# Layer-normalised causal attention and ternary feed-forward block with residual sum

A Trainium2 kernel in raw Bass, and a series of changes to it. Each change is traced through the code, then its result is given.

The kernel is written as one instruction stream per engine, and each stream walks the same list `ORDER`, which `schedule` lays out when the kernel is built. The tensor engine fills PSUM banks in rotation: three in `vbank`, emptied by the Vector engine, and two pairs in `abank`, emptied mostly by the Scalar engine. The counts `v_full`, `v_free`, `a_full` and `a_free` order most of the fills and reads. Tokens are normalised by quarters of 512, turned into query, key and value rows, and attended in eight chunks (`c`), each a batch, a group of four heads and a 512-token half. SP and Scalar queues load the inputs under one semaphore per group of loads, Pool clears buffers and does side work, and SP stores the sums of `y_sb`.

## The inputs

The reference program's inputs, by name, type and shape:

~~~text
L0_attn_x: float32 [2, 1024, 128]
L0_attn_Wq: float32 [24, 128]
L0_attn_Wk: float32 [24, 128]
L0_attn_Wv: float32 [128, 128]
L0_attn_Wo: float32 [128, 128]
L0_attn_scale: float32 []
L0_ffn_fast_b: float32 [16, 16]
L0_ffn_w_fc: float32 [512, 128]
L0_ffn_w_proj: float32 [128, 512]
L0_ffn_u: float32 [512, 16]
L0_ffn_v: float32 [16, 128]
L0_ffn_gate: float32 []
~~~

## The kernel

This version passes the check below. Parts that the changes do not touch are left out, as marked.

~~~python
import concourse.bass as bass
from concourse import mybir
from contextlib import ExitStack
import numpy as np
B, T, C, H = 2, 1024, 128, 8
HD = C // H
HID, RANK = 512, 16
P = 128
NT = B * T // P
TPB = T // P
HG = 4
G = H // HG
CH = 512
NCH = T // CH
TPC = CH // P
NC = B * G * NCH
HC = HID // P
FP = HC // 2
NPART = 3
NQ = 3 * H
MROW = 3 * NPART * NPART
NEG = -1.0e30
LN_EPS = 1e-05
MIN_SCALE = 1e-05
PSLOTS = 5
TICK, WARM = 3.41, 1.275
VB, AB = 3, 2
CID, CMASK = 0, P
CDIR = 2 * P
CONE = CDIR + NQ
C16 = CONE + 2
HID16, HMASK16, HSEL16 = 0, P, 2 * P
HEND = HSEL16 + 8 * P
CEND = C16 + HEND // 2
# ... lines 35 to 59 left out
CHUNKS = [(0, 0, 0), (0, 1, 0), (0, 0, 1), (0, 1, 1), (1, 0, 1), (1, 1, 1), (1, 0, 0), (1, 1, 0)]
def coords(c):
    return CHUNKS[c]
def quarter(b, chunk):
    return b * NCH + chunk
def closing(q):
    return max(c for c in range(NC) if quarter(coords(c)[0], coords(c)[2]) == q)
def max_units(c):
    chunk = coords(c)[2]
    first = TPC * chunk
    groups = [(0, [(first + n, 0, CH)]) for n in range(TPC)] if chunk else []
    groups += [(chunk, [(first, 0, P), (first + 1, P, 2 * P)])]
    groups += [(chunk, [(first + n, 0, (n + 1) * P)]) for n in range(2, TPC)]
    return [(half, pair, tiles) for half, tiles in groups for pair in range(HG // 2)]
def steps(c):
    chunk = coords(c)[2]
    out = []
    for j in range(TPC * (chunk + 1)):
        first = max(0, P * (j - TPC * chunk))
        out.append((j, first, CH - first))
    return out
def diagonal(c, step):
    return steps(c)[step][0] >= TPC * coords(c)[2]
STEP0 = [sum(len(steps(k)) for k in range(c)) for c in range(NC + 1)]
QUARTERS = B * NCH
LAST = quarter(coords(NC - 1)[0], coords(NC - 1)[2])
LAST_ST = ("st", NC - 1, len(steps(NC - 1)) - 1, 1)
STEPS = [(c, n) for c in range(NC) for n in range(len(steps(c)))]
CLOSED = sorted(range(QUARTERS), key=closing)
def spec(item):
# ... lines 90 to 152 left out
    if kind == "st":
# ... lines 154 to 156 left out
        if n >= PSLOTS:
            deps.append(("pv",) + STEPS[n - PSLOTS])
        return cols / 2400 + 0.003, "a", "act", \
            0.075 + 2 * cols / 1200 + (1.3 if item[1:] == (0, 0, 0) else 0), deps
    if kind == "pv":
        deps = [("st", c, item[2], 1)] + [("v", quarter(b, k)) for k in range(chunk + 1)]
        if item[2] == 0 and c >= 1:
            deps.append(("ocopy", c - 1))
        return 4 * steps(c)[item[2]][2] / 2400 + 0.02, None, None, 0, deps
    if kind == "ocopy":
        return 0, None, "act", 0.5, [("pv", c, len(steps(c)) - 1)] + ([("oT", c - 2)] if c >= 2 else [])
    assert kind == "oT"
    return 0.43, "v", "dve", 0.65, [("ocopy", c)] + ([("oT", c - 1)] if c else [])
IDLE = {("weights", "wqk"): 12, ("xT", 0): 7, ("qk", 0): 2, ("sel", 0, 0): 6}
SWITCH, ISSUE = 0.09, 0.05
PASSED = {'maxima': 0.66, 'scores': 0.8, 'values': -13.11, 'first': 1.35, 'second': 0.76, 'norms': -0.39, 'tokens': -8.52, 'later': 0.87, 'hidden': 1.25,
          'project': 1.1, 'maxima_T': 0.53, 'sums': 0.97, 'outs': 1.12}
LEADS = {'maxima': 0.36, 'later': 1.2, 'hidden': 0.53}
def schedule():
    maxima, scores, sums, outs = [], [], [], []
    for c in range(NC):
        maxima += [("max", c, u) for u in range(len(max_units(c)))] + [("top", c), ("prep", c)]
        for n in range(len(steps(c))):
            scores += [("st", c, n, 0), ("st", c, n, 1)]
        sums += [("pv", c, n) for n in range(len(steps(c)))] + [("ocopy", c)]
        outs.append(("oT", c))
        q = quarter(coords(c)[0], coords(c)[2])
        if c == closing(q):
            outs += [("oB", q)] + [("y", q, half) for half in range(2)]
    begun = [("y0", LAST, n) for n in range(TPC)]
    sums = sums[:-2] + [begun[0]] + sums[-2:] + [begun[1], outs[-4], begun[2], outs[-3], begun[3]] + outs[-2:]
    outs = outs[:-4]
    def prologue(q):
        return [("xT", q), ("qk", q), ("mid", q), ("low", q)] + [("sel", q, g) for g in range(G)] + [("v", q)]
# ... lines 191 to 207 left out
    def slots(item):
        return 2 if item[0] == "max" else 1
    def begins(item):
        kind = item[0]
        mode = {"max": "row", "st": "row", "pv": "column"}.get(kind, "full")
        pair = max_units(item[1])[item[2]][1] if kind == "max" else item[3] if kind == "st" else None
        groups = list(range(HG)) if pair is None else [2 * pair, 2 * pair + 1]
        at = max([array["next"]] + [array["ends"][h] for h in groups])
        if mode != array["mode"]:
            at = max(array["ends"]) + SWITCH
        return at, mode, groups
# ... lines 219 to 231 left out
    def run(at, work):
        while work > 1e-9:
            while at >= tick[0] + TICK:
                tick[:] = tick[0] + TICK, 0.0, tick[1] >= WARM
            slow = 1 if tick[2] else 2
            part = min(work, (tick[0] + TICK - at) / slow)
            tick[1] += part
            at += part * slow
            work -= part
        return at
# ... lines 242 to 274 left out
    def late(name):
        ahead = left["scores"] / works["scores"] - left[name] / works[name]
        return PASSED[name] + (20.0 if name in LEADS and ahead > LEADS[name] else 0.0)
# ... lines 278 to 289 left out
ORDER = schedule()
VEC_UNITS = [y for x in ORDER if spec(x)[1] == "v" for y in ([x + (0,), x + (1,)] if x[0] == "max" else [x])]
ACT_UNITS = [x for x in ORDER if spec(x)[1] == "a"]
VEC_AT = {x: n for n, x in enumerate(VEC_UNITS)}
ACT_AT = {x: n for n, x in enumerate(ACT_UNITS)}
SEL_AT = {x: n for n, x in enumerate(x for x in ORDER if x[0] == "sel")}
def build(nc, x, Wq, Wk, Wv, Wo, scale, fast_b, w_fc, w_proj, u, v, gate, consts, out):
    f32, bf16 = mybir.dt.float32, mybir.dt.bfloat16
    ALU, ACT, AX = mybir.AluOpType, mybir.ActivationFunctionType, mybir.AxisListType
    ctx = ExitStack()
    with ctx:
        def sb(name, shape, dt=f32):
            return ctx.enter_context(nc.sbuf_tensor(name, shape, dt))
        def ps(name, shape):
            return ctx.enter_context(nc.psum_tensor(name, shape, f32))
        def sem(name):
            return ctx.enter_context(nc.semaphore(name))
# ... lines 307 to 333 left out
        V = sb("V", [P, NT, H, 32])
# ... lines 335 to 363 left out
        def _(sp):
            xv = x.rearrange("b (n p) c -> p (b n) c", p=P)
            ov = out.rearrange("b (n p) c -> p (b n) c", p=P)
            def load_tokens(q):
                sp.dma_start(x_sb[:, TPC * q:TPC * (q + 1), :], xv[:, TPC * q:TPC * (q + 1), :]).then_inc(ld_x[q], 16)
            load_tokens(0)
            sp.dma_start(k_sb[:, CID:CID + P], consts[:, CID:CID + P]).then_inc(ld_id, 16)
            sp.dma_start(k_sb[:, CDIR:C16], consts[:, CDIR:C16]).then_inc(ld_k, 16)
            sp.dma_start(k_sb[:, C16:CEND], consts[:, C16:CEND]).then_inc(ld_16, 16)
            sp.dma_start(wfc_sb[:, :, :], w_fc.rearrange("(j p) c -> p j c", p=P)).then_inc(ld_fc, 16)
            load_tokens(1)
            sp.dma_start(mask_row[:, CH - P:CH], consts[:, CMASK:CMASK + P]).then_inc(ld_mask, 16)
            sp.dma_start(Wv_sb[:, :], Wv).then_inc(ld_vo, 16)
            sp.dma_start(Wo_sb[:, :], Wo).then_inc(ld_vo, 16)
# ... lines 378 to 384 left out
            for item in ORDER:
                if item[0] == "y":
                    if item[1] != LAST:
                        sp.wait_ge(v_free, VEC_AT[item] + 1)
                    else:
                        sp.wait_ge(last_summed, item[2] + 1)
                    t0 = item[1] * TPC + item[2] * TPC // 2
                    sp.dma_start(ov[:, t0:t0 + TPC // 2, :], y_sb[:, t0:t0 + TPC // 2, :]).then_inc(stored, 16)
            sp.wait_ge(stored, 16 * B * NCH * 2)
        @block.gpsimd
        def _(pool):
            chain = [0]
            def link(ins):
                chain[0] += 1
                ins.then_inc(pool_chain, 1)
                pool.wait_ge(pool_chain, chain[0])
            nc.gpsimd.memset(mask_row[:, 0:CH - P], 0.0).then_inc(mask_zero, 1)
            nc.gpsimd.memset(res[:, :, :], 0.0).then_inc(res_zero, 1)
            nc.gpsimd.memset(part_hm[:, :].bitcast(f32), 0.0).then_inc(parts_zero, 1)
            nc.gpsimd.memset(V[:, :, :, HD:32], 1.0).then_inc(ones_ready, 1)
            nc.gpsimd.memset(M16[:, :, :, :, :].rearrange("p s n h r -> p (s n h r)").bitcast(f32), 0.0
                             ).then_inc(m_zero, 1)
            pool.wait_ge(m_zero, 1)
            wp = wpj_sb[:, :].rearrange("p (j c) -> p j c", j=HC)
            ternaries = ((wfc_sb[:, :, :], fc_sc[:, 0, :, None].to_broadcast([P, HC, C]), fc_signs, w1_ready),
                         (wp, pj_sc[:, 0:1, None].to_broadcast([P, HC, C]), pj_signs, w2_ready))
            for item in ORDER:
                if item[0] == "ternary":
                    w, sc, signs, ready = ternaries[item[1]]
                    pool.wait_ge(signs, 2)
                    above, below = tern[:, item[1], 0, :, :], tern[:, item[1], 1, :, :]
                    link(nc.gpsimd.tensor_tensor(above, above, below, ALU.subtract))
                    link(nc.gpsimd.tensor_tensor(below, above, w, ALU.subtract))
                    link(nc.gpsimd.tensor_tensor(below, below, w, ALU.add))
                    nc.gpsimd.tensor_tensor(w, below, sc, ALU.mult).then_inc(ready, 1)
                elif item[0] == "xn" and item[1]:
                    q = item[1]
                    pool.wait_ge(rstd_ready, 2)
                    for n in range(TPC * q, TPC * (q + 1)):
                        last = nc.gpsimd.tensor_scalar(xn[:, n, :], x_sb[:, n, :], mv[:, n, 0:1], rstd[:, n:n + 1],
                                                       ALU.subtract, ALU.mult)
                    last.then_inc(xn_ready, 1)
                elif item[0] == "low" and item[1]:
                    q = item[1]
                    cols = slice(q * CH, (q + 1) * CH)
                    pool.wait_ge(mid_ready, q + 1)
                    nc.gpsimd.tensor_tensor(part_lo[:, cols], res[:, q % 2, :], part_hm[:, cols],
                                            ALU.subtract).then_inc(lo_ready, 1)
                elif item[0] == "square":
                    f = item[1]
                    q, j = f // FP, 2 * (f % FP)
                    r = r2[:, j:j + 2, q * CH:(q + 1) * CH]
                    pool.wait_ge(a_free, ACT_AT[("ffn", f)] + 1)
                    nc.gpsimd.tensor_tensor(r, r, r, ALU.mult).then_inc(r2_ready, 1)
                elif item[0] == "prep":
                    c = item[1]
                    s = c % 2
                    pool.wait_ge(maxima_ready, c + 1)
                    if c >= 2:
                        pool.wait_ge(v_full, VEC_AT[("maxT", c - 2)] + 1)
                    neg = nmax[:, s, :, :]
                    m = [M16[:, s, :, :, MROW + k] for k in range(NPART)]
                    link(nc.gpsimd.tensor_copy(m[0], neg))
                    link(nc.gpsimd.tensor_tensor(nres[:, :, :], neg, m[0], ALU.subtract))
                    link(nc.gpsimd.tensor_copy(m[1], nres[:, :, :]))
                    nc.gpsimd.tensor_tensor(m[2], nres[:, :, :], m[1], ALU.subtract).then_inc(prep_ready, 1)
                    pool.wait_ge(prep_ready, c + 1)
        @block.vector
        def _(dve):
            chain = [0]
            def link(ins):
                chain[0] += 1
                ins.then_inc(dve_chain, 1)
                dve.wait_ge(dve_chain, chain[0])
            def filled(unit):
                dve.wait_ge(v_full, VEC_AT[unit] + 1)
                return vbank[VEC_AT[unit] % VB]
            for item in ORDER:
                kind = item[0]
                if kind == "var":
                    q = item[1]
                    dve.wait_ge(ld_x[q], 16)
                    for n in range(TPC * q, TPC * (q + 1)):
                        last = nc.vector.bn_stats(stats[:, n, :], x_sb[:, n, :])
                    link(last)
                    for n in range(TPC * q, TPC * (q + 1)):
                        last = nc.vector.bn_aggr(mv[:, n, :], stats[:, n, :])
                    link(last)
                    s = slice(TPC * q, TPC * (q + 1))
                    nc.vector.tensor_scalar(var[:, s], mv[:, s, 1], LN_EPS, None, ALU.add).then_inc(var_ready, 1)
                elif kind == "mix":
                    dve.wait_ge(ld_qk, 48)
                    dve.wait_ge(ld_id, 16)
                    dve.wait_ge(ld_k, 16)
                    nc.vector.scalar_tensor_tensor(out=mix[:, :], in0=k_sb[0:NQ, CID:CID + NQ],
                                                   scalar=scale_c[:, 0:1], in1=k_sb[0:NQ, CDIR:CDIR + NQ],
                                                   op0=ALU.mult, op1=ALU.add).then_inc(mix_ready, 1)
                elif kind == "rstd":
                    part = item[1]
                    s = slice(0, TPC) if part == 0 else slice(TPC, NT)
                    dve.wait_ge(std_ready, part + 1)
                    link(nc.vector.reciprocal(rstd[:, s], std[:, s]))
                    link(nc.vector.tensor_tensor(nwt[:, s], rstd[:, s], rstd[:, s], ALU.mult))
                    link(nc.vector.tensor_tensor(nwt[:, s], nwt[:, s], var[:, s], ALU.mult))
                    link(nc.vector.tensor_scalar(nwt[:, s], nwt[:, s], -0.5, 1.5, ALU.mult, ALU.add))
                    nc.vector.tensor_tensor(rstd[:, s], rstd[:, s], nwt[:, s], ALU.mult).then_inc(rstd_ready, 1)
                elif kind == "xn" and item[1] == 0:
                    dve.wait_ge(rstd_ready, 1)
                    for n in range(TPC):
                        last = nc.vector.tensor_scalar(xn[:, n, :], x_sb[:, n, :], mv[:, n, 0:1], rstd[:, n:n + 1],
                                                       ALU.subtract, ALU.mult)
                    last.then_inc(xn_ready, 1)
                elif kind == "weights":
                    src = filled(item)
                    if item[1] == "wqk":
                        ins = nc.vector.tensor_copy(wqkT[:, :], src[:, 0:2 * NQ])
                    elif item[1] == "wvo":
                        ins = nc.vector.tensor_copy(wvoT[:, :, :], src[:, 0:2 * P].rearrange("p (k c) -> p k c", c=P))
                    elif item[1] == "lora_u":
                        ins = nc.vector.tensor_copy(uT[:, :], src[0:RANK, :])
                    elif item[1] == "lora_b":
                        ins = nc.vector.tensor_scalar(loraB[:, :], src[0:RANK, :], gate_c[:, 0:1], None, ALU.mult)
                    elif item[1] == "w1":
                        ins = nc.vector.tensor_copy(w1T[:, :], src[:, :])
                    else:
                        ins = nc.vector.tensor_copy(w2T[:, :, :], src[:, :].rearrange("p (j c) -> p j c", j=HC))
                    ins.then_inc(v_free, 1)
                elif kind == "qk":
                    q = item[1]
# ... lines 514 to 516 left out
                    if q == 0:
                        dve.wait_ge(res_zero, 1)
                    if q >= 2:
                        dve.wait_ge(mid_ready, q - 1)
                        dve.wait_ge(lo_ready, q - 1)
                    nc.vector.tensor_tensor(res[64:64 + 2 * NQ, q % 2, :], src[0:2 * NQ, :], part_hm[0:2 * NQ, cols],
                                            ALU.subtract).then_inc(v_free, 1)
                elif kind == "low" and item[1] == 0:
                    q = item[1]
                    cols = slice(q * CH, (q + 1) * CH)
                    dve.wait_ge(mid_ready, q + 1)
                    nc.vector.tensor_tensor(part_lo[:, cols], res[:, q % 2, :], part_hm[:, cols],
                                            ALU.subtract).then_inc(lo_ready, 1)
                elif kind == "signs":
                    if item[1] == 0:
# ... lines 532 to 542 left out
                    else:
                        dve.wait_ge(ld_pj, 16)
                        link(nc.vector.tensor_reduce(out=pj_sc[:, 1:2], in_=wpj_sb[:, :], op=ALU.add, axis=AX.X,
                                                     apply_absolute_value=True))
                        link(nc.vector.tensor_scalar(pj_sc[:, 0:1], pj_sc[:, 1:2], 1.0 / HID, MIN_SCALE,
                                                     ALU.mult, ALU.max))
                        nc.vector.tensor_scalar(pj_sc[:, 1:2], pj_sc[:, 0:1], 0.5, None, ALU.mult)
                        link(nc.vector.tensor_scalar(pj_sc[:, 2:3], pj_sc[:, 0:1], -0.5, None, ALU.mult))
                        for k, op in enumerate((ALU.is_gt, ALU.is_lt)):
                            nc.vector.tensor_scalar(tern[:, 1, k, :, :].rearrange("p j c -> p (j c)"), wpj_sb[:, :],
                                                    pj_sc[:, 1 + k:2 + k], None, op).then_inc(pj_signs, 1)
                elif kind == "max":
                    c = item[1]
                    half, pair, tiles = max_units(c)[item[2]]
                    if item[2] == 0 and c >= 2:
                        dve.wait_ge(prep_ready, c - 1)
                    if item[1:] == (0, 0):
                        dve.wait_ge(mask_zero, 1)
                        dve.wait_ge(ld_mask, 16)
                    for n in range(2):
                        h = 2 * pair + n
                        src = filled(item + (n,))
                        for i, at, keys in tiles:
                            s_n, top = src[:, at:at + keys], pm[:, c % 2, half, i % TPC, h:h + 1]
                            if half < coords(c)[2]:
                                last = nc.vector.tensor_reduce(out=top, in_=s_n, op=ALU.max, axis=AX.X, negate=True)
                            else:
                                last = nc.vector.tensor_tensor_reduce(
                                    out=s_n, in0=s_n, in1=mask_row[:, CH - keys:CH], scale=1.0, scalar=NEG,
                                    op0=ALU.add, op1=ALU.max, accum_out=top)
                        last.then_inc(v_free, 1)
                elif kind == "top":
                    c = item[1]
                    dve.wait_ge(v_free, VEC_AT[("max", c, len(max_units(c)) - 1, 1)] + 1)
                    if coords(c)[2]:
                        ins = nc.vector.scalar_tensor_tensor(out=nmax[:, c % 2, :, :], in0=pm[:, c % 2, 1, :, :],
                                                             scalar=-1.0, in1=pm[:, c % 2, 0, :, :],
                                                             op0=ALU.mult, op1=ALU.min)
                    else:
                        ins = nc.vector.tensor_scalar(nmax[:, c % 2, :, :], pm[:, c % 2, 0, :, :], -1.0, None, ALU.mult)
                    ins.then_inc(maxima_ready, 1)
                elif kind == "maxT":
                    b, g, chunk = coords(item[1])
                    q = Qr[:, g, b * T + chunk * CH:b * T + (chunk + 1) * CH]
                    src = filled(item)
                    nc.vector.tensor_tensor(q, src[:, :], q, ALU.add).then_inc(v_free, 1)
                elif kind == "oT":
                    c = item[1]
                    b, g, chunk = coords(c)
                    o = filled(item)[:, :].rearrange("p (n h r) -> p n h r", n=TPC, h=HG)
                    link(nc.vector.reciprocal(inv[:, c % 2, :, :], o[:, :, :, HD]))
                    nc.vector.tensor_tensor(on[:, quarter(b, chunk), :, g, :, :], o[:, :, :, 0:HD],
                                            inv[:, c % 2, :, :, None].to_broadcast([P, TPC, HG, HD]),
                                            ALU.mult).then_inc(v_free, 1)
                elif kind == "oB":
                    src = filled(item)
                    nc.vector.tensor_copy(onT[:, item[1], :], src[:, :]).then_inc(v_free, 1)
                elif kind == "y":
                    _, q, half = item
                    t0, n = q * TPC + half * TPC // 2, TPC // 2
                    if q != LAST:
                        src, done = filled(item)[:, 0:n * P], v_free
                    else:
                        dve.wait_ge(last_full, half + 1)
                        src, done = abank[ACT_AT[("y0", LAST, 0)] % AB][:, half, 0:n * P], last_summed
                    nc.vector.tensor_tensor(y_sb[:, t0:t0 + n, :], src.rearrange("p (n c) -> p n c", n=n),
                                            x_sb[:, t0:t0 + n, :], ALU.add).then_inc(done, 1)
        @block.scalar
        def _(act):
            def filled(unit):
                act.wait_ge(a_full, ACT_AT[unit] + 1)
                return abank[ACT_AT[unit] % AB]
            act.dma_start(Wq_sb[:, :], Wq).then_inc(ld_qk, 16)
            act.dma_start(Wk_sb[:, :], Wk).then_inc(ld_qk, 16)
            act.dma_start(scale_c[:, :], scale.to_broadcast([NQ, 1])).then_inc(ld_qk, 16)
            for item in ORDER:
                kind = item[0]
                if kind == "std":
                    s = slice(0, TPC) if item[1] == 0 else slice(TPC, NT)
                    act.wait_ge(var_ready, 1 if item[1] == 0 else QUARTERS)
                    nc.scalar.activation(std[:, s], var[:, s], ACT.Sqrt).then_inc(std_ready, 1)
                elif kind == "xT":
                    src = filled(item)
                    nc.scalar.copy(xnT[:, item[1] * CH:(item[1] + 1) * CH], src[:, 0, :]).then_inc(a_free, 1)
                elif kind == "qk":
                    q = item[1]
                    act.wait_ge(v_full, VEC_AT[item] + 1)
                    if q == 0:
                        act.wait_ge(parts_zero, 1)
                    nc.scalar.copy(part_hm[0:2 * NQ, q * CH:(q + 1) * CH],
                                   vbank[VEC_AT[item] % VB][0:2 * NQ, :]).then_inc(hi_ready, 1)
                elif kind == "mid":
                    q = item[1]
                    cols = slice(q * CH, (q + 1) * CH)
                    act.wait_ge(v_free, VEC_AT[("qk", q)] + 1)
                    nc.scalar.copy(part_hm[64:64 + 2 * NQ, cols], res[64:64 + 2 * NQ, q % 2, :]).then_inc(mid_ready, 1)
                elif kind == "sel":
                    _, q, g = item
                    cols = slice(q * CH, (q + 1) * CH)
                    act.wait_ge(keys_full, SEL_AT[item] + 1)
                    keys = abank[ACT_AT[item] % AB][:, 1, :]
                    nc.scalar.activation(Kr[:, g, cols], keys, ACT.Identity,
                                         bias=k_sb[:, CONE:CONE + 1]).then_inc(k_rows, 1)
                    nc.scalar.copy(Qr[:, g, cols], filled(item)[:, 0, :]).then_inc(a_free, 1)
                elif kind == "v":
                    q = item[1]
                    src = filled(item)
                    if q == 0:
                        act.wait_ge(ones_ready, 1)
                    nc.scalar.copy(V[:, q * TPC:(q + 1) * TPC, :, 0:HD],
                                   src[:, 0, :].rearrange("p (n h d) -> p n h d", h=H, d=HD)).then_inc(a_free, 1)
                elif kind == "ffn":
                    q, j = item[1] // FP, 2 * (item[1] % FP)
# ... lines 656 to 658 left out
                elif kind == "st":
# ... lines 660 to 662 left out
                    if n >= PSLOTS and pair == 0:
                        act.wait_ge(pv_done, n - PSLOTS + 1)
                    src = filled(item)
                    nc.scalar.activation(Pr[:, n % PSLOTS, 2 * pair:2 * pair + 2, 0:cols], src[:, :, 0:cols],
                                         ACT.Exp).then_inc(a_free, 1)
                elif kind == "ocopy":
                    c = item[1]
                    act.wait_ge(pv_done, STEP0[c + 1])
                    if c >= 2:
                        act.wait_ge(v_full, VEC_AT[("oT", c - 2)] + 1)
                    nc.scalar.copy(oT[:, c % 2, :], obank[:, :]).then_inc(o_copied, 1)
        @block.tensor
        def _(pe):
            def empty(unit):
                if unit in VEC_AT:
                    n = VEC_AT[unit]
                    if n >= VB:
                        pe.wait_ge(v_free, n - VB + 1)
                    return vbank[n % VB]
                n = ACT_AT[unit]
                if n >= AB:
                    pe.wait_ge(a_free, n - AB + 1)
                return abank[n % AB]
            def vec_read(unit):
                pe.wait_ge(v_free, VEC_AT[unit] + 1)
            def act_read(unit):
                pe.wait_ge(a_free, ACT_AT[unit] + 1)
            def hidden_part(o, q, n, first):
                t = (q * TPC + n) * P
                at = n % 2 * P
                for j in range(HC):
                    nc.tensor.matmul(o[:, at:at + P], r2[:, j, t:t + P], w2T[:, j, :],
                                     start=j == 0 and first, stop=False)
            def keep_clock(n):
                zeros = mask_row[:, 0:CH // 2].bitcast(bf16)
                for _ in range(n):
                    nc.tensor.matmul(obank[:, :], zeros[:, 0:P], zeros, start=True, stop=True)
            pe.wait_ge(mask_zero, 1)
            for item in ORDER:
                kind = item[0]
                if item in IDLE:
                    keep_clock(IDLE[item])
                if kind == "weights":
                    o = empty(item)
                    if item[1] == "wqk":
                        pe.wait_ge(ld_id, 16)
                        pe.wait_ge(ld_qk, 48)
                        pe.wait_ge(mix_ready, 1)
                        nc.tensor.matmul(o[:, 0:NQ], Wq_sb[:, :], mix[:, :], start=True, stop=True)
                        last = nc.tensor.matmul(o[:, NQ:2 * NQ], Wk_sb[:, :], k_sb[0:NQ, CID:CID + NQ],
                                                start=True, stop=True)
                    elif item[1] == "wvo":
                        pe.wait_ge(ld_id, 16)
                        pe.wait_ge(ld_vo, 32)
                        nc.tensor.transpose(o[:, 0:P], Wv_sb[:, :], ident)
                        last = nc.tensor.transpose(o[:, P:2 * P], Wo_sb[:, :], ident)
                    elif item[1] == "lora_u":
                        pe.wait_ge(ld_lora, 64)
                        for j in range(HC):
                            last = nc.tensor.transpose(o[0:RANK, j * P:(j + 1) * P], u_sb[:, j, :], ident)
                    elif item[1] == "lora_b":
                        vec_read(("weights", "lora_u"))
                        last = nc.tensor.matmul(o[0:RANK, :], fb_sb[:, :], uT[:, :], start=True, stop=True)
                    elif item[1] == "w1":
                        pe.wait_ge(w1_ready, 1)
                        vec_read(("weights", "lora_b"))
                        for j in range(HC):
# ... lines 730 to 732 left out
                    else:
                        pe.wait_ge(w2_ready, 1)
                        for j in range(HC):
                            last = nc.tensor.transpose(o[:, j * P:(j + 1) * P], wpj_sb[:, j * P:(j + 1) * P], ident)
                    last.then_inc(v_full, 1)
                elif kind == "xT":
                    q = item[1]
                    o = empty(item)
                    pe.wait_ge(xn_ready, q + 1)
                    if q == 0:
                        pe.wait_ge(ld_id, 16)
                    for n in range(TPC):
                        last = nc.tensor.transpose(o[:, 0, n * P:(n + 1) * P], xn[:, q * TPC + n, :], ident)
                    last.then_inc(a_full, 1)
                elif kind == "qk":
# ... lines 748 to 751 left out
                    nc.tensor.matmul(o[0:2 * NQ, :], wqkT[:, :], xnT[:, q * CH:(q + 1) * CH], start=True,
                                     stop=True).then_inc(v_full, 1)
                elif kind == "sel":
                    _, q, g = item
                    cols = slice(q * CH, (q + 1) * CH)
                    o = empty(item)
                    pe.wait_ge(ld_16, 16)
                    pe.wait_ge(mid_ready, q + 1)
                    pe.wait_ge(lo_ready, q + 1)
                    for side in (1, 0):
                        nc.tensor.matmul(o[:, side, :], sel16[:, 2 * side * G + g, :], part_hm[:, cols],
# ... lines 763 to 785 left out
                elif kind == "max":
# ... lines 787 to 789 left out
                    if item[2] == 0:
                        act_read(("sel", quarter(b, chunk), g))
                        pe.wait_ge(k_rows, SEL_AT[("sel", quarter(b, chunk), g)] + 1)
                    o = [empty(item + (n,)) for n in range(2)]
                    k0 = b * T + half * CH
                    for i, at, keys in tiles:
                        q0 = b * T + i * P
                        for n in range(2):
# ... lines 798 to 800 left out
                            if i == tiles[-1][0]:
                                last.then_inc(v_full, 1)
                elif kind == "maxT":
                    c = item[1]
                    o = empty(item)
                    pe.wait_ge(prep_ready, c + 1)
                    for n in range(TPC):
                        last = nc.tensor.matmul(o[:, n * P:(n + 1) * P],
                                                M16[:, c % 2, n, :, :].rearrange("p j r -> p (j r)"), ident16[:, :],
                                                start=True, stop=True)
                    last.then_inc(v_full, 1)
                elif kind == "st":
                    _, c, step, pair = item
# ... lines 814 to 829 left out
                elif kind == "pv":
# ... lines 831 to 834 left out
                    if step == 0:
                        act_read(("v", quarter(b, chunk)))
                        if c:
                            pe.wait_ge(o_copied, c)
                    act_read(("st", c, step, 1))
                    for h in range(HG):
# ... lines 841 to 844 left out
                elif kind == "oT":
                    c = item[1]
                    o = empty(item)
                    pe.wait_ge(o_copied, c + 1)
                    for n in range(TPC):
                        last = nc.tensor.transpose(o[:, n * P:(n + 1) * P], oT[:, c % 2, n * P:(n + 1) * P], ident)
                    last.then_inc(v_full, 1)
                elif kind == "oB":
                    q = item[1]
                    o = empty(item)
                    vec_read(("oT", closing(q)))
                    for n in range(TPC):
                        last = nc.tensor.transpose(o[:, n * P:(n + 1) * P],
                                                   on[:, q, n, :, :, :].rearrange("p g h d -> p (g h d)"), ident)
                    last.then_inc(v_full, 1)
                elif kind == "y0":
                    _, q, n = item
                    if n == 0:
                        last_pair = empty(item)
                        vec_read(("weights", "w2"))
                        pe.wait_ge(r2_ready, (q + 1) * FP)
                    hidden_part(last_pair[:, n // 2, :], q, n, first=n % 2 == 0)
                elif kind == "y":
# ... lines 868 to 870 left out
                    vec_read(("weights", "w2"))
                    pe.wait_ge(r2_ready, (q + 1) * FP)
                    for n in range(2 * half, 2 * half + 2):
                        if q != LAST:
                            hidden_part(o, q, n, first=True)
                        at = n % 2 * P
                        last = nc.tensor.matmul(o[:, at:at + P], onT[:, q, n * P:(n + 1) * P],
                                                wvoT[:, 1, :], start=False, stop=q != LAST or n % 2 == 1)
                    last.then_inc(last_full if q == LAST else v_full, 1)
_INS = ["L0_attn_x", "L0_attn_Wq", "L0_attn_Wk", "L0_attn_Wv", "L0_attn_Wo", "L0_attn_scale", "L0_ffn_fast_b",
        "L0_ffn_w_fc", "L0_ffn_w_proj", "L0_ffn_u", "L0_ffn_v", "L0_ffn_gate"]
def kernel(**inputs):
# ... lines 883 to 888 left out
    for name in _INS:
# ... lines 890 to 893 left out
        args.append(nc.dram_tensor(f"in_{name}", a.shape, _mybir.dt.from_np(a.dtype), kind="ExternalInput").ap())
    k = constants()
    arrays["in_consts"] = k
    args.append(nc.dram_tensor("in_consts", k.shape, _mybir.dt.float32, kind="ExternalInput").ap())
    args.append(nc.dram_tensor("out_y", (B, T, C), _mybir.dt.float32, kind="ExternalOutput").ap())
# ... lines 899 to 902 left out
~~~

## The check

Each version is built for the chip and then run in the instruction-level simulator with its race detector on. The run must end, and the outputs must be finite and agree with the reference within bounds. A version can fail by a data race (a PSUM bank conflict among them), a semaphore race, a deadlock, NaN or inf, wrong values, a read of memory that it has not written, or a refusal by the build. The simulator fills memory that was never written with NaN and refuses most reads of bytes that still belong to an earlier tile.

## Change 1, to the kernel above

This one passes the check and is taken as given; a later change starts from it.

~~~diff
--- before.py
+++ after.py
@@ -166,12 +166,12 @@
     if kind == "ocopy":
         return 0, None, "act", 0.5, [("pv", c, len(steps(c)) - 1)] + ([("oT", c - 2)] if c >= 2 else [])
     assert kind == "oT"
-    return 0.43, "v", "dve", 0.65, [("ocopy", c)] + ([("oT", c - 1)] if c else [])
+    return 0.43, "v", "dve", 0.65, [("ocopy", c)]
 IDLE = {("weights", "wqk"): 12, ("xT", 0): 7, ("qk", 0): 2, ("sel", 0, 0): 6}
 SWITCH, ISSUE = 0.09, 0.05
-PASSED = {'maxima': 0.66, 'scores': 0.8, 'values': -13.11, 'first': 1.35, 'second': 0.76, 'norms': -0.39, 'tokens': -8.52, 'later': 0.87, 'hidden': 1.25,
-          'project': 1.1, 'maxima_T': 0.53, 'sums': 0.97, 'outs': 1.12}
-LEADS = {'maxima': 0.36, 'later': 1.2, 'hidden': 0.53}
+PASSED = {"maxima": 0.75, "scores": 0.8, "values": -3.9, "first": -0.5, "second": -0.3, "norms": 0.25, "tokens": 0.5, "later": 0.5,
+          "hidden": 0.7, "project": 1.05, "maxima_T": 0.9, "sums": 0.8, "outs": 0.65}
+LEADS = {"maxima": 0.18, "later": 0.95, "hidden": 0.89}
 def schedule():
     maxima, scores, sums, outs = [], [], [], []
     for c in range(NC):
@@ -712,7 +712,6 @@
                         last = nc.tensor.matmul(o[:, NQ:2 * NQ], Wk_sb[:, :], k_sb[0:NQ, CID:CID + NQ],
                                                 start=True, stop=True)
                     elif item[1] == "wvo":
-                        pe.wait_ge(ld_id, 16)
                         pe.wait_ge(ld_vo, 32)
                         nc.tensor.transpose(o[:, 0:P], Wv_sb[:, :], ident)
                         last = nc.tensor.transpose(o[:, P:2 * P], Wo_sb[:, :], ident)
~~~

## Change 2, to the kernel above

~~~diff
--- before.py
+++ after.py
@@ -712,7 +712,6 @@
                         last = nc.tensor.matmul(o[:, NQ:2 * NQ], Wk_sb[:, :], k_sb[0:NQ, CID:CID + NQ],
                                                 start=True, stop=True)
                     elif item[1] == "wvo":
-                        pe.wait_ge(ld_id, 16)
                         pe.wait_ge(ld_vo, 32)
                         nc.tensor.transpose(o[:, 0:P], Wv_sb[:, :], ident)
                         last = nc.tensor.transpose(o[:, P:2 * P], Wo_sb[:, :], ident)
~~~

The change removes the tensor engine's wait on `ld_id` ahead of the `wvo` transposes and keeps the wait on `ld_vo`. Two things are to be checked: whether an item earlier in `ORDER` makes the tensor engine wait for `ld_id` before `wvo` is reached, and whether all of `ident` lies in the columns of `k_sb` whose load raises `ld_id`.

SP issues the load of `k_sb[:, CID:CID + P]`, which raises `ld_id`, ahead of the loads of `Wv_sb` and `Wo_sb`, which raise `ld_vo`. All three span 128 partitions, so each is split over 16 DMA engines. `pe.wait_ge(ld_vo, 32)` passes only when all 16 engines have posted both increments. The Trainium skill's page "DMA: Bandwidth & Descriptors" states that an engine consumes its ring in order and that a semaphore increment lands only after every earlier write from that engine. Each engine's `ld_vo` increments thus stand behind its share of the `ld_id` data. This holds wherever `ORDER` puts `wvo` relative to `wqk` and `("xT", 0)`, which wait for `ld_id` themselves.

`CID` is 0 and `P` is 128, so that load fills columns 0 to 127 of all partitions, the size a 128 by 128 transpose needs. At quarter 0 `xT` reads `ident` too, and of the loads of `k_sb` it names `ld_id` alone in its waits. The loads of `k_sb` from `CDIR` (256) and `C16` (282) touch none of those columns. Both transposes read landed data.

Verdict: it passes the check.

Result: the version passed the check.

## Change 3, to the kernel above

~~~diff
--- before.py
+++ after.py
@@ -417,19 +417,6 @@
                     link(nc.gpsimd.tensor_tensor(below, above, w, ALU.subtract))
                     link(nc.gpsimd.tensor_tensor(below, below, w, ALU.add))
                     nc.gpsimd.tensor_tensor(w, below, sc, ALU.mult).then_inc(ready, 1)
-                elif item[0] == "xn" and item[1]:
-                    q = item[1]
-                    pool.wait_ge(rstd_ready, 2)
-                    for n in range(TPC * q, TPC * (q + 1)):
-                        last = nc.gpsimd.tensor_scalar(xn[:, n, :], x_sb[:, n, :], mv[:, n, 0:1], rstd[:, n:n + 1],
-                                                       ALU.subtract, ALU.mult)
-                    last.then_inc(xn_ready, 1)
-                elif item[0] == "low" and item[1]:
-                    q = item[1]
-                    cols = slice(q * CH, (q + 1) * CH)
-                    pool.wait_ge(mid_ready, q + 1)
-                    nc.gpsimd.tensor_tensor(part_lo[:, cols], res[:, q % 2, :], part_hm[:, cols],
-                                            ALU.subtract).then_inc(lo_ready, 1)
                 elif item[0] == "square":
                     f = item[1]
                     q, j = f // FP, 2 * (f % FP)
@@ -459,6 +446,8 @@
             def filled(unit):
                 dve.wait_ge(v_full, VEC_AT[unit] + 1)
                 return vbank[VEC_AT[unit] % VB]
+            nc.vector.memset(mask_row[:, :], 0.0).then_inc(mask_zero, 1)
+            dve.wait_ge(mask_zero, 1)
             for item in ORDER:
                 kind = item[0]
                 if kind == "var":
@@ -479,18 +468,16 @@
                     nc.vector.scalar_tensor_tensor(out=mix[:, :], in0=k_sb[0:NQ, CID:CID + NQ],
                                                    scalar=scale_c[:, 0:1], in1=k_sb[0:NQ, CDIR:CDIR + NQ],
                                                    op0=ALU.mult, op1=ALU.add).then_inc(mix_ready, 1)
-                elif kind == "rstd":
-                    part = item[1]
-                    s = slice(0, TPC) if part == 0 else slice(TPC, NT)
-                    dve.wait_ge(std_ready, part + 1)
+                elif kind == "xn":
+                    q = item[1]
+                    s = slice(TPC * q, TPC * (q + 1))
+                    dve.wait_ge(std_ready, q + 1)
                     link(nc.vector.reciprocal(rstd[:, s], std[:, s]))
                     link(nc.vector.tensor_tensor(nwt[:, s], rstd[:, s], rstd[:, s], ALU.mult))
                     link(nc.vector.tensor_tensor(nwt[:, s], nwt[:, s], var[:, s], ALU.mult))
                     link(nc.vector.tensor_scalar(nwt[:, s], nwt[:, s], -0.5, 1.5, ALU.mult, ALU.add))
-                    nc.vector.tensor_tensor(rstd[:, s], rstd[:, s], nwt[:, s], ALU.mult).then_inc(rstd_ready, 1)
-                elif kind == "xn" and item[1] == 0:
-                    dve.wait_ge(rstd_ready, 1)
-                    for n in range(TPC):
+                    link(nc.vector.tensor_tensor(rstd[:, s], rstd[:, s], nwt[:, s], ALU.mult))
+                    for n in range(TPC * q, TPC * (q + 1)):
                         last = nc.vector.tensor_scalar(xn[:, n, :], x_sb[:, n, :], mv[:, n, 0:1], rstd[:, n:n + 1],
                                                        ALU.subtract, ALU.mult)
                     last.then_inc(xn_ready, 1)
~~~

The change removes the Pool engine's `xn` and `low` branches, adds a Vector memset of all of `mask_row`, and folds `rstd` into a Vector `xn` branch for every quarter. Two things are to be checked: whether `part_lo` is written and `lo_ready` raised for each quarter after the first, and whether the writes of `mask_row` by Pool, Vector and the `ld_mask` load are ordered where they overlap.

The removed Pool branch served `low` for every quarter after the first, and the Vector branch that stays is `elif kind == "low" and item[1] == 0`. That branch raises `lo_ready` once, while `sel` executes `pe.wait_ge(lo_ready, q + 1)` and asks for 2 at quarter 1. `part_lo` loses its writer for those quarters, and the tensor engine would stop there. This fault lies inside the loops over `ORDER`.

Before those loops, Pool issues `nc.gpsimd.memset(mask_row[:, 0:CH - P], 0.0)`, columns 0 to 383, and Vector issues `nc.vector.memset(mask_row[:, :], 0.0)`, columns 0 to 511. No wait stands ahead of either, and `dve.wait_ge(mask_zero, 1)` comes after the Vector write. The engines run independently, so two writes of 384 shared columns have no order. The `ld_mask` load into columns 384 to 511 is equally unordered against the Vector memset.

The memsets open both streams, so their race is met before the missing `lo_ready`. Both memsets store zero, so a chip would hold the same bytes in the 384 shared columns, but the check forbids unordered writes.

Verdict: it fails with a data race.

Result: the version failed with a data race.

~~~text
RaceCondition: Single-core race (core 0)
WRITE(mask_row) without proper synchronization with prior op WRITE(mask_row) which is Pool instruction #5, but this WRITE is only synchronized with Pool instructions through #4.
Prior Instruction I-87 :  PL Memset out=[dt.float32@mask_row_set:[[512, 128], [1, 384]]] mode=Const constant=0  update:S[mask_zero]++1
Current Instruction I-205 : DVE Memset out=[dt.float32@mask_row_set:[[512, 128], [1, 512]]] mode=Const constant=0  update:S[mask_zero]++1
~~~

## Change 4, on top of change 1

~~~diff
--- before.py
+++ after.py
@@ -398,8 +398,6 @@
                 chain[0] += 1
                 ins.then_inc(pool_chain, 1)
                 pool.wait_ge(pool_chain, chain[0])
-            nc.gpsimd.memset(mask_row[:, 0:CH - P], 0.0).then_inc(mask_zero, 1)
-            nc.gpsimd.memset(res[:, :, :], 0.0).then_inc(res_zero, 1)
             nc.gpsimd.memset(part_hm[:, :].bitcast(f32), 0.0).then_inc(parts_zero, 1)
             nc.gpsimd.memset(V[:, :, :, HD:32], 1.0).then_inc(ones_ready, 1)
             nc.gpsimd.memset(M16[:, :, :, :, :].rearrange("p s n h r -> p (s n h r)").bitcast(f32), 0.0
@@ -417,19 +415,6 @@
                     link(nc.gpsimd.tensor_tensor(below, above, w, ALU.subtract))
                     link(nc.gpsimd.tensor_tensor(below, below, w, ALU.add))
                     nc.gpsimd.tensor_tensor(w, below, sc, ALU.mult).then_inc(ready, 1)
-                elif item[0] == "xn" and item[1]:
-                    q = item[1]
-                    pool.wait_ge(rstd_ready, 2)
-                    for n in range(TPC * q, TPC * (q + 1)):
-                        last = nc.gpsimd.tensor_scalar(xn[:, n, :], x_sb[:, n, :], mv[:, n, 0:1], rstd[:, n:n + 1],
-                                                       ALU.subtract, ALU.mult)
-                    last.then_inc(xn_ready, 1)
-                elif item[0] == "low" and item[1]:
-                    q = item[1]
-                    cols = slice(q * CH, (q + 1) * CH)
-                    pool.wait_ge(mid_ready, q + 1)
-                    nc.gpsimd.tensor_tensor(part_lo[:, cols], res[:, q % 2, :], part_hm[:, cols],
-                                            ALU.subtract).then_inc(lo_ready, 1)
                 elif item[0] == "square":
                     f = item[1]
                     q, j = f // FP, 2 * (f % FP)
@@ -459,6 +444,8 @@
             def filled(unit):
                 dve.wait_ge(v_full, VEC_AT[unit] + 1)
                 return vbank[VEC_AT[unit] % VB]
+            nc.vector.memset(mask_row[:, :], 0.0).then_inc(mask_zero, 1)
+            dve.wait_ge(mask_zero, 1)
             for item in ORDER:
                 kind = item[0]
                 if kind == "var":
@@ -479,18 +466,16 @@
                     nc.vector.scalar_tensor_tensor(out=mix[:, :], in0=k_sb[0:NQ, CID:CID + NQ],
                                                    scalar=scale_c[:, 0:1], in1=k_sb[0:NQ, CDIR:CDIR + NQ],
                                                    op0=ALU.mult, op1=ALU.add).then_inc(mix_ready, 1)
-                elif kind == "rstd":
-                    part = item[1]
-                    s = slice(0, TPC) if part == 0 else slice(TPC, NT)
-                    dve.wait_ge(std_ready, part + 1)
+                elif kind == "xn":
+                    q = item[1]
+                    s = slice(TPC * q, TPC * (q + 1))
+                    dve.wait_ge(std_ready, q + 1)
                     link(nc.vector.reciprocal(rstd[:, s], std[:, s]))
                     link(nc.vector.tensor_tensor(nwt[:, s], rstd[:, s], rstd[:, s], ALU.mult))
                     link(nc.vector.tensor_tensor(nwt[:, s], nwt[:, s], var[:, s], ALU.mult))
                     link(nc.vector.tensor_scalar(nwt[:, s], nwt[:, s], -0.5, 1.5, ALU.mult, ALU.add))
-                    nc.vector.tensor_tensor(rstd[:, s], rstd[:, s], nwt[:, s], ALU.mult).then_inc(rstd_ready, 1)
-                elif kind == "xn" and item[1] == 0:
-                    dve.wait_ge(rstd_ready, 1)
-                    for n in range(TPC):
+                    link(nc.vector.tensor_tensor(rstd[:, s], rstd[:, s], nwt[:, s], ALU.mult))
+                    for n in range(TPC * q, TPC * (q + 1)):
                         last = nc.vector.tensor_scalar(xn[:, n, :], x_sb[:, n, :], mv[:, n, 0:1], rstd[:, n:n + 1],
                                                        ALU.subtract, ALU.mult)
                     last.then_inc(xn_ready, 1)
~~~

The change removes Pool's memsets of `mask_row` and `res` and its `xn` and `low` branches, adds a Vector memset of `mask_row`, and merges `rstd` into a per-quarter Vector `xn`. Two things are to be checked: whether `std_ready` reaches `q + 1` for every quarter that `xn` awaits, and whether `res` is zeroed and `res_zero` raised before the first `qk` subtraction.

In the version it starts from, `std` covers two slices, columns 0 to 3 and then 4 to 15, and `rstd` waits for counts 1 and 2 of `std_ready`. The merged `xn` executes `dve.wait_ge(std_ready, q + 1)`, which asks for 3 at quarter 2 and 4 at quarter 3. Two increments cannot meet that.

The Pool memset of `res` carried `.then_inc(res_zero, 1)` and leaves with it. `qk` at `q == 0` still executes `dve.wait_ge(res_zero, 1)`, and `low` still reads all of `res[:, q % 2, :]`. Both faults lie inside the loop over `ORDER`.

An earlier place breaks first. Vector's opening instruction clears `mask_row[:, :]`, columns 0 to 511. SP's seventh load writes `mask_row[:, CH - P:CH]`, columns 384 to 511, and none of the seven has a wait in front. The Vector stream and the tensor engine wait for `mask_zero`; SP issues this load without doing so. The removed Pool memset stopped at column 383, clear of the load. Now two writes of the same 128 columns are unordered, and a late memset could erase the mask.

Verdict: it fails with a data race.

Result: the version failed with a data race.

~~~text
RaceCondition: Single-core race (core 0)
WRITE(mask_row) without proper synchronization with prior op WRITE(mask_row) which is DVE instruction #1, but this WRITE is only synchronized with DVE instructions through #0. The current op is SDMA packets on HWDGE queue of SP (qSPDynamicHW) engines 0,1,2,3,4,5,6,7,8,9,10,11,12,13,14,15 (#6 on engine 0).
Prior Instruction I-203 : DVE Memset out=[dt.float32@mask_row_set:[[512, 128], [1, 512]]] mode=Const constant=0  update:S[mask_zero]++1
Current Instruction I-58 :  SP DMACopy out=[dt.float32@mask_row_set+384:[[512, 128], [1, 128]]] in=[dt.float32@in_consts_set+128:[[922, 128], [1, 128]]] queue=qSPDynamicHW mode=Copy oob_is_err=True cce_op=AluOpType.bypass single_packet=False ant_dge_precooked=True  update:S[ld_mask]+=16
~~~
